# A change to a kernel

A Trainium2 kernel in raw Bass. Each change is traced through the code before it is run; then its result is given, and at the end why.

## The inputs

The reference program's inputs, by name, type and shape:

~~~text
x: float32 [16, 64, 128, 128]
L0_conv_bias: float32 [1, 64, 1, 1]
L0_conv_up_filter: float32 [12, 12]
L0_conv_dn_filter: float32 [12, 12]
L1_conv_ln1_w: float32 [1, 64, 1, 1]
L1_conv_ln1_b: float32 [1, 64, 1, 1]
L1_conv_pw1_w: float32 [128, 64]
L1_conv_pw1_b: float32 [128]
L1_conv_dw_w: float32 [128, 1, 3, 3]
L1_conv_dw_b: float32 [128]
L1_conv_sca_w: float32 [64, 64]
L1_conv_sca_b: float32 [64]
L1_conv_pw2_w: float32 [64, 64]
L1_conv_pw2_b: float32 [64]
L1_conv_ln2_w: float32 [1, 64, 1, 1]
L1_conv_ln2_b: float32 [1, 64, 1, 1]
L1_conv_pw3_w: float32 [128, 64]
L1_conv_pw3_b: float32 [128]
L1_conv_pw4_w: float32 [64, 64]
L1_conv_pw4_b: float32 [64]
L1_conv_beta1: float32 [1, 64, 1, 1]
L1_conv_beta2: float32 [1, 64, 1, 1]
~~~

## The kernel

This version passes the check below. Parts that the changes do not touch are left out, as marked.

~~~python
from contextlib import ExitStack
import concourse.bass as bass
from concourse import mybir
F32 = mybir.dt.float32
F32R = mybir.dt.float32r
BF16 = mybir.dt.bfloat16
I32 = mybir.dt.int32
ALU = mybir.AluOpType
ACT = mybir.ActivationFunctionType
AX = mybir.AxisListType
P = 128
UP = 2 * P
# ... lines 13 to 16 left out
SLOPE = 0.2
# ... lines 18 to 20 left out
def build(nc, x, bias, up_filter, dn_filter, ln1_w, ln1_b, pw1_w, pw1_b, dw_w, dw_b, sca_w, sca_b,
          pw2_w, pw2_b, ln2_w, ln2_b, pw3_w, pw3_b, pw4_w, pw4_b, beta1, beta2, out):
    B, C, H, W = x.shape
    assert (C, H, W) == (64, P, P) and tuple(up_filter.shape) == (TAPS, TAPS)
    IMGS = B * C
    STEPS = IMGS // 2
    HW = H * W
    HALF = HW // 2
    CHUNK_ROWS = 16
    CHUNKS = H // CHUNK_ROWS
    BLOCK_ROWS = 4
# ... lines 32 to 37 stand in the diff
    l0_half = l0_out.rearrange("n (s r) w -> s n (r w)", s=2)
    out_half = out.rearrange("b c (s r) w -> s (b c) (r w)", s=2)
    with ExitStack() as ctx:
        def sb(name, shape, dt=F32):
            return ctx.enter_context(nc.sbuf_tensor(name, shape, dt))
        def sem(name):
            return ctx.enter_context(nc.semaphore(name))
        bank = [ctx.enter_context(nc.psum_tensor(f"bank{i}", [P, 512], F32)) for i in range(8)]
# ... lines 46 to 63 left out
        BAND = 2 * UP
        tap_of = sb("tap_of", [P, BAND], I32)
        res = sb("res", [P, HALF])
        gate = sb("gate", [P, HALF])
        split = sb("split", [P, 2, CHUNK_ROWS + 2, W + 2], F32R)
        paired = sb("paired", [P, 2, CHUNK_ROWS + 2, W + 2], F32R)
        masked = gate[:, 0:PAIRS * BAND].rearrange("p (t o) -> p t o", t=PAIRS)
        t_out = sb("t_out", [P, 2, 2, N])
        part = sb("part", [P, 4, 2, N], F32R)
        tapped = gate[:, PAIRS * BAND:PAIRS * BAND + 9 * P].rearrange("p (t o) -> p t o", t=9)
# ... lines 74 to 81 stand in the diff
            for d in dims.values():
                n *= d
            at = used.get(id(home), 0)
            used[id(home)] = at + n
# ... lines 86 to 100 stand in the diff
        band2 = gate[:, 0:PAIRS * 2 * UP].rearrange("p (s o) -> p s o", s=PAIRS)
        used.clear()
        PADW = W + 6
        raw2 = work(res_home, "p (s m w) -> p s m w", s=2, m=4, w=W)
        x_pad = work(res_home, "p (s m w) -> p s m w", s=2, m=4, w=PADW)
        z_pad = work(res_home, "p (s q r m w) -> p s q r m w", s=2, q=2, r=2, m=4, w=PADW)
        y2 = work(res_home, "p (s m w) -> p s m w", s=2, m=4, w=W)
        rawc = sb("rawc", [P, 2, CHUNK_ROWS + 2, W])
        masked2 = rawc[:, :, :, :].rearrange("p s r w -> p (s r w)")[:, 0:PAIRS * UP].rearrange(
            "p (t o) -> p t o", t=PAIRS)
        bias_bc = rawc[:, :, :, :].rearrange("p s r w -> p (s r w)")[:, PAIRS * UP:PAIRS * UP + IMGS].rearrange(
            "p (b c) -> p b c", b=B)
        w_hi = sb("w_hi", [P, 9, P], F32R)
# ... lines 114 to 117 left out
        t_gate2 = sb("t_gate2", [P, 2, N])
# ... lines 119 to 156 left out
        vector_landed = sem("vector_landed")
        tap_index = sem("tap_index")
        dve_prep = sem("dve_prep")
        pool_prep = sem("pool_prep")
        taps_ready = sem("taps_ready")
        corr_ready = sem("corr_ready")
# ... lines 163 to 180 stand in the diff
        y_stored = [sem(f"y_stored{i}") for i in range(2)]
        rank_known = sem("rank_known")
        g_bands = sem("g_bands")
        g_chain = sem("g_chain")
        g_landed = [sem(f"g_landed{i}") for i in range(2)]
        g_zeroed = sem("g_zeroed")
# ... lines 187 to 193 left out
        pe_prep = sem("pe_prep")
# ... lines 195 to 236 left out
        tgate2_ready = sem("tgate2_ready")
        gate2_ready = sem("gate2_ready")
        pw4_done = sem("pw4_done")
        sum_ready = sem("sum_ready")
        outb_ready = sem("outb_ready")
        out_stored = [sem(f"out_stored{i}") for i in range(2)]
# ... lines 243 to 248 stand in the diff
            for g in range(8):
                step(g, g // 2, g % 4, live(g))
            with eng.Fori(2, STEPS // 4) as i:
                for k in range(4):
                    step(i * 4 + k, i * 2 + k // 2, k, [True] * lags)
            for g in range(STEPS, STEPS + lags - 1):
                step(g, g // 2, g % 4, live(g))
# ... lines 256 to 264 left out
        def by_rank(eng, separable, general):
            eng.wait_ge(rank_known, 1)
            flag = eng.value_load(is_rank1[0:1, 0:1], min_val=0, max_val=1)
            with eng.If(flag > 0):
                separable()
            with eng.Else():
                general()
# ... lines 272 to 288 left out
        PIECES = ((0, 6), (6, 12), (12, CHUNK_ROWS + 2))
        PIECE_AT = ((0,), (1,), (2,), ())
        def ln2_index(b):
            return 2 * b if not (isinstance(b, int) and b == B) else 2 * B - 1
        @block.sync
        def _(sp):
            for f, src in enumerate((up_filter, dn_filter)):
# ... lines 296 to 299 left out
            def load(u, slot, wait):
                if wait:
                    sp.wait_ge(x_biased, u - 1)
                sp.dma_start(raw[:, slot, :, :], x_rows[:, bass.ds(u * 4, 4), :]).then_inc(x_landed[slot], 16)
            def store(u, slot):
                sp.wait_ge(y_ready, u * 2 + 2)
                sp.dma_start(l0_rows[:, bass.ds(u * 4, 4), :], y[:, slot, :, :]).then_inc(y_stored[slot], 16)
            def load_chunk(b, c, slot, wait=True):
# ... lines 308 to 315 left out
                lo = 1 if c == 0 else 0
                n = CHUNK_ROWS + 2 - lo - (1 if c == CHUNKS - 1 else 0)
                row = 0 if c == 0 else c * CHUNK_ROWS - 1
                for s in range(2):
                    sp.dma_start(rawc[64 * s:64 * s + 64, slot, lo:lo + n, :],
# ... lines 321 to 330 left out
            def separable():
# ... lines 332 to 340 left out
                load_first(x_biased, True)
# ... lines 342 to 345 left out
            def general():
                def unit(u, slot, now, before):
                    if now:
                        if not (isinstance(u, int) and u < 2):
# ... lines 350 to 360 left out
            by_rank(sp, separable, general)
# ... lines 362 to 369 left out
            def load_res(b, q):
                if not (isinstance(b, int) and b == 0):
# ... lines 372 to 385 left out
            def batch(b, conv, tail, nxt):
                def stages(*parts):
                    for q in parts if nxt else ():
                        load_stage(b + 1, q)
                def stores(*parts):
                    for q in parts if tail else ():
                        store_out(b - 1, q)
                def residuals(*parts):
                    for q in parts if conv else ():
# ... lines 395 to 427 left out
        def _(pool):
            for lo, n, base, step, per_row in ((0, UP, PAD_LO + 1, -1, 2), (UP, P, PAD_LO, -2, 1),
                                               (UP + P, P, P + PAD_LO, -2, 1)):
                pool.iota(tap_of[:, lo:lo + n], [[step, n]], base=base,
                          channel_multiplier=per_row).then_inc(tap_index, 1)
            pool.iota(diag_of[:, :], [[-1, P]], base=0, channel_multiplier=1).then_inc(tap_index, 1)
            for n, at in enumerate(range(0, P, 32)):
                pool.wait_ge(tap_index, 4 + n)
                pool.iota(part_of[at:at + 32, :], [[0, P]], base=0, channel_multiplier=1).then_inc(tap_index, 1)
# ... lines 437 to 443 left out
            def prep(ins):
                made[0] += 1
                ins.then_inc(pool_prep, 1)
                pool.wait_ge(pool_prep, made[0])
# ... lines 448 to 461 left out
            for n, taps in enumerate(((0, 1, 2), (6, 7, 8), (0, 3, 6), (2, 5, 8), (0,), (2,), (6,), (8,))):
# ... lines 463 to 465 left out
            for at in (32, 64):
                prep(nc.gpsimd.tensor_copy(corr_o[:, at:at + 8], corr_o[:, 0:8]))
# ... lines 468 to 476 left out
            for dst, corners in ((edge_top, (4, 5)), (edge_bottom, (6, 7))):
                for at, n in zip((0, W - 1), corners):
                    prep(where(colsum[:, 0:1], n))
                    prep(nc.gpsimd.tensor_tensor(dst[:, at:at + 1], dst[:, at:at + 1], colsum[:, 0:1], ALU.add))
# ... lines 481 to 483 left out
            pool.wait_ge(filt_landed, 48)
            for b in range(1, B):
                pool.tensor_copy(bias_bc[:, b, :], bias_bc[:, 0, :]).then_inc(bias_spread, 1)
            if B > 1:
                pool.wait_ge(bias_spread, B - 1)
            bias_flat = bias_bc[:, :, :].rearrange("p b c -> p (b c)")
# ... lines 490 to 503 stand in the diff
                pool.wait_ge(g_zeroed, 2)
                def unit(u, slot, now, before):
                    pool.wait_ge(g_landed[slot], (u - slot) * 8 + 16)
                    if not (isinstance(u, int) and u < 2):
                        pool.wait_ge(g_up_done, u * 4 - 4)
                    pool.tensor_tensor(x_pad[:, slot, :, 3:3 + W], raw2[:, slot, :, :],
# ... lines 510 to 512 left out
            by_rank(pool, separable, general)
            pool.memset(split[:, :, :, 0:W + 2:W + 1].bitcast(F32), 0.0).then_inc(pads_zeroed, 1)
            pool.memset(paired[:, :, :, 0:W + 2:W + 1].bitcast(F32), 0.0).then_inc(pads_zeroed, 1)
            pool.wait_ge(pads_zeroed, 2)
            pool.memset(paired[C:P, :, CHUNK_ROWS + 1, :].bitcast(F32), 0.0).then_inc(pads_zeroed, 1)
            pool.wait_ge(pads_zeroed, 3)
            def split_lo(b, c, piece):
                slot, q = c % 2, b * CHUNKS + c
                lo, hi = PIECES[piece]
                if c == 0:
                    lo = max(lo, 1)
# ... lines 524 to 527 left out
                pool.tensor_tensor(split[C:P, slot, lo:hi, 1:W + 1], rawc[C:P, slot, lo:hi, :],
                                   split[C:P, slot, lo:hi, 1:W + 1], ALU.subtract).then_inc(split_done, 1)
                pool.wait_ge(split_done, q * len(PIECES) + piece + 1)
            def tail_lo(source, hi_ready, n, slot, done):
                pool.wait_ge(hi_ready, n + 1)
                pool.tensor_tensor(part[:, slot, 1, :], source, part[:, slot, 0, :],
                                   ALU.subtract).then_inc(done, 1)
# ... lines 535 to 548 left out
                    following = (b, i // BLOCKS + 1) if i < SPLIT_AT else (b + 1, 0)
                    if conv and i < SPLIT_AT or nxt and i >= SPLIT_AT:
                        for piece in PIECE_AT[i % BLOCKS]:
                            split_lo(*following, piece)
                    if tail and conv and 0 <= j - 1 < TAIL:
                        tail_lo(gate2[:, (j - 1) % 2, :], gate2_hi_ready, (b - 1) * TAIL + j - 1,
                                2 + (j - 1) % 2, gate2_parts)
# ... lines 556 to 611 stand in the diff
                                 start=True, stop=True).then_inc(pe_prep, 1)
            pe.wait_ge(corr_ready, 1)
            nc.tensor.matmul(bank[7][:, P:2 * P], corr_o[:, :], ident[:, :], start=True, stop=True)
            nc.tensor.matmul(bank[7][:, 2 * P:3 * P], w_nat[:, 1, :, :].rearrange("p a c -> p (a c)"),
                             ident[:, :], start=True, stop=True)
            for n, dst in ((2, bank[7][:, 3 * P:3 * P + C]), (3, bank[7][:, 3 * P + C:4 * P]), (4, bank[4][:, 0:C])):
                mm = nc.tensor.matmul(dst, w_nat[0:C, n, :, :].rearrange("p a c -> p (a c)"),
                                      ident[0:C, 0:C], start=True, stop=True)
# ... lines 620 to 626 stand in the diff
                def unit(u, slot, now, before):
                    if now:
                        pe.wait_ge(g_biased, u + 1)
                        for q in range(2):
                            for h in range(2):
                                acc = bank[2 * q + h]
                                if not (isinstance(u, int) and u < 1):
                                    pe.wait_ge(g_z_ready, u * 4 - 3 + 2 * q + h)
                                taps = range(q, PAIRS, 2)
                                for t in taps:
                                    at = 3 + (t + q - 6) // 2
                                    mm = nc.tensor.matmul(acc[:, :], band2[:, t, h * P:(h + 1) * P],
                                                          x_pad[:, slot, :, at:at + W],
                                                          start=(t == q), stop=(t == taps[-1]))
                                mm.then_inc(g_up_done, 1)
                    if before:
                        pe.wait_ge(g_z_ready, u * 4)
                        if not (isinstance(u, int) and u < 2):
                            pe.wait_ge(g_y_ready, u - 1)
                        n = 0
                        for t in range(PAIRS):
                            q = (t + 1) % 2
                            at = 3 + (t - 5 - q) // 2
                            for h in range(2):
                                mm = nc.tensor.matmul(bank[4][:, :], band2[:, t, UP + h * P:UP + (h + 1) * P],
                                                      z_pad[:, 1 - slot, q, h, :, at:at + W],
                                                      start=(n == 0), stop=(n == 2 * PAIRS - 1))
                                n += 1
                        mm.then_inc(g_down_done, 1)
                each_unit(pe, unit, True)
            by_rank(pe, separable, general)
            def conv_block(b, i):
# ... lines 659 to 666 left out
                if not (isinstance(b, int) and b == 0 and i < 3):
                    pe.wait_ge(gate_done, n - (1, 1, 4)[i] if i < 3 else n - 2)
                acc = bank[i % 3]
                def window(tile, t):
                    lo = BLOCK_ROWS * j + t // 3
                    return tile[:, slot, lo:lo + BLOCK_ROWS, t % 3:t % 3 + W]
                for t in range(3):
                    nc.tensor.matmul(acc[:, :], w_lo_pair[:, t, :], window(paired, t), start=(t == 0),
                                     stop=False, skip_group_check=True)
                nc.tensor.matmul(acc[:, :], w_lo_col[:, :], col_pair[:, slot, BLOCK_ROWS * j:BLOCK_ROWS * (j + 1), :],
                                 start=False, stop=False, skip_group_check=True)
                nc.tensor.matmul(acc[:, :], w_lo_last[:, :], window(paired, 8), start=False,
                                 stop=False, skip_group_check=True)
                nc.tensor.matmul(acc[:, :].rearrange("p (r w) -> p r w", w=W)[:, :, 0:W:W - 1],
                                 corr_part[:, :], edge_cols[:, :, :], start=False, stop=False,
                                 skip_group_check=True)
                if i == 0:
                    nc.tensor.matmul(acc[:, 0:W], corr_part[:, :], edge_top[:, :], start=False,
                                     stop=False, skip_group_check=True)
                if i == SLOTS - 1:
                    nc.tensor.matmul(acc[:, N - W:N], corr_part[:, :], edge_bottom[:, :],
                                     start=False, stop=False, skip_group_check=True)
                for t in range(9):
                    mm = nc.tensor.matmul(acc[:, :], w_hi[:, t, :], window(split, t), start=False,
                                          stop=(t == 8), skip_group_check=True)
                mm.then_inc(conv_done, 1)
# ... lines 693 to 699 left out
            def three_terms(acc, w, data):
                nc.tensor.matmul(acc[:, :], w[:, 1, :], data[:, 0, :], start=True, stop=False)
                nc.tensor.matmul(acc[:, :], w[:, 0, :], data[:, 0, :], start=False, stop=False)
                return nc.tensor.matmul(acc[:, :], w[:, 0, :], data[:, 1, :], start=False, stop=True)
            def pw2_block(b, j):
                if j >= 2:
                    pe.wait_ge(x2_ready, b * TAIL + j - 1)
                elif not (isinstance(b, int) and b == 0):
                    pe.wait_ge(sum_ready, b * TAIL - 1 + j)
                pe.wait_ge(gate_parts, b * TAIL + j + 1)
                three_terms(bank[3 + j % 2], w2_part, part[:, j % 4, :, :]).then_inc(pw2_done, 1)
            def ffn_block(b, j):
                n = b * TAIL + j
                if j >= 2:
# ... lines 714 to 716 left out
                    three_terms(bank[3 + j % 2], w4_part, part[:, 2 + j % 2, :, :]).then_inc(pw4_done, 1)
                if j < TAIL:
                    pe.wait_ge(x2_parts, n + 1)
                    if not (isinstance(b, int) and b == 0 and j < 1):
                        pe.wait_ge(tgate2_ready, n)
                    three_terms(bank[5], w3_part[:, :, 1, :], part[:, j % 2, :, :]).then_inc(u2_done, 1)
                    if not (isinstance(b, int) and b == 0 and j < 1):
                        pe.wait_ge(gate2_ready, n)
                    three_terms(bank[6], w3_part[:, :, 0, :], part[:, j % 2, :, :]).then_inc(u1_done, 1)
            def batch(b, conv, tail, nxt):
                for i in range(SLOTS):
                    if tail and i == LN2_AT + 2:
                        swap_stats(ln2_index(b))
                    if tail and i == FFN_AT:
                        pe.wait_ge(ln2_ready, b)
                        for o in range(2):
                            mm = nc.tensor.matmul(bank[7][:, 8 + o:9 + o], wbd3[:, o, :], ln2ab[:, 1:2],
                                                  start=True, stop=True)
                        mm.then_inc(b3_done, 1)
# ... lines 736 to 754 left out
        def _(act):
# ... lines 756 to 758 left out
            for n, (src, rows) in enumerate(((pw1_w, P), (pw3_w, P), (pw2_w, C), (pw4_w, C), (sca_w, C))):
                for s in range(2):
                    act.dma_start(w_nat[0:rows, n, s, :], src[:, :]).then_inc(const_landed, 16)
            def col_load(n, src, lo=0):
                for s in range(2):
                    act.dma_start(col[64 * s:64 * s + 64, n:n + 1], src[lo:lo + C, :]).then_inc(vector_landed, 16)
# ... lines 765 to 767 left out
            col_load(SCAB, sca_b.rearrange("(c a) -> c a", a=1))
            col_load(PW2B, pw2_b.rearrange("(c a) -> c a", a=1))
            col_load(LN2W, ln2_w.rearrange(vec4))
            col_load(LN2B, ln2_b.rearrange(vec4))
            col_load(PW3B1, pw3_b.rearrange("(c a) -> c a", a=1))
            col_load(PW3B2, pw3_b.rearrange("(c a) -> c a", a=1), C)
# ... lines 774 to 808 stand in the diff
                    for n in range(4):
                        q, h = n // 2, n % 2
                        act.wait_ge(g_up_done, u * 4 + n + 1)
                        if n == 0 and not (isinstance(u, int) and u < 2):
                            act.wait_ge(g_down_done, u - 1)
                        nc.scalar.activation(z_pad[:, slot, q, h, :, 3:3 + W],
# ... lines 815 to 821 stand in the diff
                lo, hi = (1 if c == 0 else 0), CHUNK_ROWS + (1 if c == CHUNKS - 1 else 2)
                act.wait_ge(chunk_landed[slot], b * (16 * CHUNKS) + (c - slot) * 16 + 32)
                flat = rawc[:, slot, lo:hi, :].rearrange("p r w -> p (r w)")
                nc.scalar.activation(flat, flat, ACT.Identity, bias=ln1ab[:, 1:2],
                                     scale=ln1ab[:, 0:1]).then_inc(chunk_normed, 1)
            def pair_chunk(b, c):
                slot, q = c % 2, b * CHUNKS + c
                lo, hi = (1 if c == 0 else 0), CHUNK_ROWS + (1 if c == CHUNKS - 1 else 2)
                act.wait_ge(chunk_normed, q + 1)
                if not (isinstance(b, int) and b == 0 and c < 2):
                    act.wait_ge(conv_done, (q - 1) * BLOCKS)
                nc.scalar.activation(paired[0:C, slot, lo:hi, 1:W + 1], rawc[0:C, slot, lo:hi, :],
                                     ACT.Copy).then_inc(pair_top, 1)
            def col_chunk(b, c):
                slot = c % 2
                rows = CHUNK_ROWS - (1 if c == CHUNKS - 1 else 0)
                nc.scalar.activation(col_pair[0:C, slot, 0:rows, 1:W], rawc[0:C, slot, 2:2 + rows, 0:W - 1],
                                     ACT.Copy).then_inc(col_lower, 1)
            def gate_block(b, i):
                n = b * SLOTS + i
                act.wait_ge(conv_done, n + 1)
                if not (isinstance(b, int) and b == 0 and i < 2):
# ... lines 844 to 849 left out
            def gate_hi(b, j):
                if j >= 4:
                    act.wait_ge(pw2_done, b * TAIL + j - 3)
                nc.scalar.activation(part[:, j % 4, 0, :], gate[:, j * N:(j + 1) * N],
                                     ACT.Copy).then_inc(gate_hi_ready, 1)
            def x2_hi(b, j):
# ... lines 856 to 858 left out
                nc.scalar.activation(part[:, j % 2, 0, :], res[:, j * N:(j + 1) * N],
                                     ACT.Copy).then_inc(x2_hi_ready, 1)
            def ffn_block(b, j):
                n = b * TAIL + j
                if 1 <= j <= TAIL:
# ... lines 864 to 866 left out
                    nc.scalar.activation(part[:, 2 + (j - 1) % 2, 0, :], gate2[:, (j - 1) % 2, :],
                                         ACT.Copy).then_inc(gate2_hi_ready, 1)
                if j < TAIL:
                    act.wait_ge(u2_done, n + 1)
                    if not (isinstance(b, int) and b == 0 and j < 2):
                        act.wait_ge(gate2_ready, n - 1)
                    nc.scalar.activation(t_gate2[:, j % 2, :], bank[5][:, :], ACT.Identity,
# ... lines 874 to 929 left out
        def _(dve):
            made = [0]
            def prep(ins):
                made[0] += 1
                ins.then_inc(dve_prep, 1)
                dve.wait_ge(dve_prep, made[0])
# ... lines 936 to 949 left out
            prep(nc.vector.tensor_tensor(resid[:, :, :, :], ratio[:, :, :, :], resid[:, :, :, :], ALU.subtract))
# ... lines 951 to 963 left out
            dve.wait_ge(tap_index, 13)
            for a in range(2):
                for lo, hi, f in ((0, UP, 0), (UP, BAND, 1)):
                    for t in range(PAIRS):
                        ins = nc.vector.tensor_scalar(masked[:, t, lo:hi], tap_of[:, lo:hi], float(t),
                                                      pairs[:, 2 * f + a, t:t + 1], ALU.is_equal, ALU.mult)
# ... lines 970 to 977 stand in the diff
                own = slice(64 * s, 64 * s + 64)
                prep(nc.vector.tensor_scalar(wsca[:, own], bank[4][:, 0:C], 1.0 / HW, None, ALU.mult))
            before_paths = made[0]
# ... lines 981 to 986 stand in the diff
                        prep(nc.vector.tensor_copy(w_hi[:, t, :], tap_bank(t)))
# ... lines 988 to 994 stand in the diff
                    for first in (32, 64):
                        for at in range(first, 96, 32):
                            lanes = slice(at, at + 32)
                            prep(nc.vector.tensor_tensor(corr[lanes, :], corr[lanes, :], corr_part[lanes, :],
                                                         ALU.subtract))
                            prep(nc.vector.tensor_copy(corr_part[lanes, :], corr[lanes, :]))
                if n == 5:
                    for s in range(2):
                        lanes, own = slice(64 * s, 64 * s + 64), slice(64 * s, 64 * s + 64)
                        for o in range(2):
                            prep(nc.vector.tensor_copy(wbd3[lanes, o, own],
                                                       bank[7][lanes, 2 * P + C * o:2 * P + C * o + C]))
                        prep(nc.vector.tensor_copy(wbd2[lanes, own], bank[7][lanes, 3 * P:3 * P + C]))
                        prep(nc.vector.tensor_copy(wbd4[lanes, own], bank[7][lanes, 3 * P + C:4 * P]))
                    prep(nc.vector.tensor_copy(w4_part[:, 0, :], wbd4[:, :]))
                    prep(nc.vector.tensor_tensor(w4_part[:, 1, :], wbd4[:, :], w4_part[:, 0, :], ALU.subtract))
                    dve.wait_ge(vector_landed, 16 * 22)
                    prep(nc.vector.tensor_tensor(colsum[:, 1:2], col[:, PW2B:PW2B + 1], col[:, BETA1:BETA1 + 1],
                                                 ALU.mult))
                    prep(nc.vector.scalar_tensor_tensor(out=col[:, OUTB:OUTB + 1], in0=col[:, PW4B:PW4B + 1],
                                                        scalar=col[:, BETA2:BETA2 + 1], in1=colsum[:, 1:2],
# ... lines 1016 to 1047 stand in the diff
                    made2[0] += 1
                    ins.then_inc(g_chain, 1)
                    dve.wait_ge(g_chain, made2[0])
                link(nc.vector.memset(filt_pad[:, :, :, :], 0.0))
                for f in range(2):
                    link(nc.vector.tensor_copy(filt_pad[:, f, 1:TAPS + 1, 1:TAPS + 1], filt[:, f, :, :]))
                    link(nc.vector.tensor_tensor(pairs1[:, f, :, :], filt_pad[:, f, 0:PAIRS, :],
# ... lines 1055 to 1058 left out
                for f in range(2):
                    for s in range(PAIRS):
                        for t in range(PAIRS):
                            ins = nc.vector.tensor_scalar(masked2[:, t, :], tap_of[:, f * UP:(f + 1) * UP],
# ... lines 1063 to 1065 left out
                        link(nc.vector.tensor_reduce(band2[:, s, f * UP:(f + 1) * UP],
                                                     masked2[:, :, :].rearrange("p t o -> p o t"), AX.X, ALU.add))
                dve.sem_inc(g_bands, 1)
                def unit(u, slot, now, before):
# ... lines 1070 to 1076 left out
                    if before:
                        dve.wait_ge(g_down_done, u)
                        if not (isinstance(u, int) and u < 3):
# ... lines 1080 to 1084 left out
                if j == 0:
                    dve.wait_ge(first_landed, 32)
                nc.vector.bn_stats(stats1[:, j, :], gate[:, j * N:(j + 1) * N]).then_inc(bn1_done, 1)
            def separable():
                def step_and_stats(g, u, k, live):
                    step(g, u, k, live)
# ... lines 1091 to 1099 stand in the diff
                    weights_out(n)
                general()
                for j in range(TAIL):
                    bn_first(j)
            by_rank(dve, separable, general_and_stats)
            CHAIN = 9
# ... lines 1106 to 1108 left out
            def norm_coefs(n, w, b_, ab, ready):
# ... lines 1110 to 1117 left out
                link(nc.vector.tensor_tensor(lnt[:, 2:3], mv[:, 0:1], bank[7][:, 0:1], ALU.subtract))
# ... lines 1119 to 1134 left out
            def split_chunk(b, c):
                slot, q = c % 2, b * CHUNKS + c
                lo, hi = (1 if c == 0 else 0), CHUNK_ROWS + (1 if c == CHUNKS - 1 else 2)
                if not (isinstance(b, int) and b == 0 and c < 2):
                    dve.wait_ge(conv_done, (q - 1) * BLOCKS)
                if c == 0:
                    nc.vector.memset(split[:, slot, 0, :].bitcast(F32), 0.0)
                    nc.vector.memset(paired[0:C, slot, 0, :].bitcast(F32), 0.0)
                if c == CHUNKS - 1:
                    nc.vector.memset(split[:, slot, CHUNK_ROWS + 1, :].bitcast(F32), 0.0)
                    nc.vector.memset(paired[0:C, slot, CHUNK_ROWS + 1, :].bitcast(F32), 0.0)
                    nc.vector.memset(paired[C:P, slot, CHUNK_ROWS, :].bitcast(F32), 0.0)
                    nc.vector.memset(col_pair[:, slot, CHUNK_ROWS - 1, :].bitcast(F32), 0.0)
                dve.wait_ge(chunk_normed, q + 1)
                nc.vector.tensor_copy(split[:, slot, lo:hi, 1:W + 1], rawc[:, slot, lo:hi, :]).then_inc(split_hi, 1)
            def pair_chunk(b, c):
                slot, q = c % 2, b * CHUNKS + c
                hi = CHUNK_ROWS + (1 if c == CHUNKS - 1 else 2)
                nc.vector.tensor_copy(paired[C:P, slot, 0:hi - 1, 1:W + 1],
                                      rawc[C:P, slot, 1:hi, :]).then_inc(pair_bottom, 1)
                rows = CHUNK_ROWS - (1 if c == CHUNKS - 1 else 0)
                nc.vector.tensor_copy(col_pair[C:P, slot, 0:rows, :],
                                      rawc[C:P, slot, 2:2 + rows, :]).then_inc(col_upper, 1)
            def gate_block(b, i, tail):
                n = b * SLOTS + i
                half, at = i // TAIL, i % TAIL
                dve.wait_ge(tgate_ready, n + 1)
                if tail and half == 0:
                    dve.wait_ge(gate_parts, (b - 1) * TAIL + at + 1)
                lanes = slice(64 * half, 64 * half + 64)
                nc.vector.scalar_tensor_tensor(
                    out=gate[lanes, at * N:(at + 1) * N], in0=bank[i % 3][0:C, :], scalar=col_o[0:C, 2:3],
                    in1=t_gate[:, i % 2, :], op0=ALU.add, op1=ALU.mult,
                    accum_out=gsum[lanes, at:at + 1]).then_inc(gate_done, 1)
# ... lines 1169 to 1181 left out
            def gate_ffn(b, j):
# ... lines 1183 to 1185 left out
                if not (isinstance(b, int) and b == 0 and j < 2):
                    dve.wait_ge(gate2_parts, n - 1)
                nc.vector.scalar_tensor_tensor(out=gate2[:, j % 2, :], in0=bank[6][:, :],
                                               scalar=bias3[:, 0:1], in1=t_gate2[:, j % 2, :],
                                               op0=ALU.add, op1=ALU.mult).then_inc(gate2_ready, 1)
            def gate_ffn_lo(b, j):
                dve.wait_ge(gate2_hi_ready, b * TAIL + j + 1)
                nc.vector.tensor_tensor(part[:, 2 + j % 2, 1, :], gate2[:, j % 2, :],
                                        part[:, 2 + j % 2, 0, :], ALU.subtract).then_inc(gate2_parts, 1)
            def add_ffn(b, o):
                slot = o // 2 % 2
                dve.wait_ge(pw4_done, b * TAIL + o + 1)
                if o % 2 == 0 and not (isinstance(b, int) and b == 0 and o < 4):
# ... lines 1199 to 1209 left out
            def batch(b, conv, tail, nxt):
                for i in range(SLOTS):
# ... lines 1212 to 1219 left out
                    if tail and i == 0:
# ... lines 1221 to 1226 left out
                        nc.vector.tensor_tensor(w2_part[:, 1, :], wbd2_b[:, :], w2_part[:, 0, :],
                                                ALU.subtract).then_inc(w2_ready, 1)
# ... lines 1229 to 1239 left out
                    if tail and i == LN2_AT + 2:
# ... lines 1241 to 1248 left out
                        nc.vector.tensor_tensor(w3_part[:, 1, :, :], wbd3_b[:, :, :], w3_part[:, 0, :, :],
                                                ALU.subtract).then_inc(w3_ready, 1)
# ... lines 1251 to 1282 left out
~~~

## The check

Each version is built for the chip and then run in the instruction-level simulator with its race detector on. The run must end, and the outputs must be finite and agree with the reference within bounds. A version can fail by a data race, a semaphore race, a deadlock, NaN or inf, wrong values, a read of memory that it has not written, or a refusal by the build. The simulator fills memory that was never written with NaN and refuses most reads of bytes that still belong to an earlier tile.

## Change 1, to the kernel above

~~~diff
--- before.py
+++ after.py
@@ -32,6 +32,11 @@
     BLOCKS = CHUNK_ROWS // BLOCK_ROWS
     N = BLOCK_ROWS * W
     TAIL = HALF // N
+    TILE = P // 2
+    UP_N = W + 6
+    UP_AT = (0, UP - UP_N)
+    DOWN_N = W // 2 + 4
+    DOWN_AT = (0, W - DOWN_N)
     l0_out = nc.dram_tensor("l0_out", [IMGS, H, W], F32, kind="Internal").ap()
     x_rows = x.rearrange("b c h w -> h (b c) w")
     l0_rows = l0_out.rearrange("n h w -> h n w")
@@ -74,8 +79,6 @@
         col_pair = sb("col_pair", [P, 2, CHUNK_ROWS, W], F32R)
         band = t_out[:, :, :, :].rearrange("p a b n -> p (a b n)")[:, 0:2 * BAND].rearrange(
             "p (a o) -> p a o", a=2)
-        band_hi, band_lo = (part[:, s, :, :].rearrange("p h n -> p (h n)").rearrange("p (a o) -> p a o", a=2)
-                            for s in range(2))
         used = {}
         def work(home, pattern, **dims):
             n = 1
@@ -86,15 +89,12 @@
             assert at + n <= home.shape[-1]
             return home[:, at:at + n].rearrange(pattern, **dims)
         res_home = res[:, :]
-        split_home = split[:, :, :, :].rearrange("p s r w -> p (s r w)")
-        paired_home = paired[:, :, :, :].rearrange("p s r w -> p (s r w)")
         raw = work(res_home, "p (s m w) -> p s m w", s=2, m=4, w=W)
         biased = work(res_home, "p (s m w) -> p s m w", s=2, m=4, w=W)
         z = work(res_home, "p (s c m u) -> p s c m u", s=2, c=2, m=2, u=UP)
         y = work(res_home, "p (s m w) -> p s m w", s=2, m=4, w=W)
-        x_hi, x_lo = (work(split_home, "p (s m w) -> p s m w", s=2, m=4, w=W) for _ in range(2))
-        s1_hi, s1_lo = (work(split_home, "p (s m u) -> p s m u", s=2, m=2, u=UP) for _ in range(2))
-        s3_hi, s3_lo = (work(paired_home, "p (s r n) -> p s r n", s=2, r=2, n=2 * W) for _ in range(2))
+        s1 = work(res_home, "p (s m u) -> p s m u", s=2, m=2, u=UP)
+        s3 = work(res_home, "p (s k m h) -> p s k m h", s=2, k=2, m=2, h=H)
         filt_pad = sb("filt_pad", [P, 2, TAPS + 2, TAPS + 2])
         pairs2 = sb("pairs2", [P, 2, PAIRS, PAIRS])
         pairs1 = sb("pairs1", [P, 2, PAIRS, TAPS + 2])
@@ -163,18 +163,17 @@
         consts_ready = sem("consts_ready")
         bias_spread = sem("bias_spread")
         bands_ready = sem("bands_ready")
+        taps_staged = sem("taps_staged")
         x_landed = [sem(f"x_landed{i}") for i in range(2)]
         x_biased = sem("x_biased")
-        x_hi_ready = sem("x_hi_ready")
-        x_split = sem("x_split")
         s1_done = sem("s1_done")
-        s1_hi_ready = sem("s1_hi_ready")
         s1_out = sem("s1_out")
+        s1_top = sem("s1_top")
+        s2_top = sem("s2_top")
         s2_done = sem("s2_done")
         z_scaled = sem("z_scaled")
         z_ready = sem("z_ready")
         s3_done = sem("s3_done")
-        s3_hi_ready = sem("s3_hi_ready")
         s3_out = sem("s3_out")
         s4_done = sem("s4_done")
         y_ready = sem("y_ready")
@@ -243,6 +242,8 @@
         block = ctx.enter_context(nc.Block())
         def tap_bank(t):
             return bank[5 + t // 4][:, t % 4 * P:t % 4 * P + P]
+        def tap_staged(t):
+            return t_gate2[:, t // 4, t % 4 * P:t % 4 * P + P] if t < 8 else tap_bank(t)
         def each_step(eng, step, lags):
             def live(g):
                 return [0 <= g - lag < STEPS for lag in range(lags)]
@@ -490,14 +491,12 @@
             def separable():
                 def unit(u, slot, now, before):
                     pool.wait_ge(x_landed[slot], (u - slot) * 8 + 16)
+                    if not (isinstance(u, int) and u < 2):
+                        pool.wait_ge(s1_done, u * 2 - 2)
                     pool.tensor_tensor(biased[:, slot, :, :], raw[:, slot, :, :],
                                        bias_flat[:, bass.ds(u * 4, 4)].unsqueeze(2).to_broadcast([P, 4, W]),
                                        ALU.add).then_inc(x_biased, 1)
-                    pool.wait_ge(x_hi_ready, u + 1)
-                    pool.tensor_tensor(x_lo[:, slot, :, :], biased[:, slot, :, :], x_hi[:, slot, :, :],
-                                       ALU.subtract).then_inc(x_split, 1)
                 each_unit(pool, unit, False)
-                pool.wait_ge(s4_done, STEPS)
             def general():
                 pool.memset(x_pad[:, :, :, :], 0.0).then_inc(g_zeroed, 1)
                 pool.memset(z_pad[:, :, :, :, :, :], 0.0).then_inc(g_zeroed, 1)
@@ -556,56 +555,82 @@
             each_batch(pool, batch)
         @block.tensor
         def _(pe):
-            def parts(t, a, lo, n):
-                return t[:, a, lo:lo + n]
+            def z_bank(par, c):
+                return bank[(1, 5)[par] + c]
+            def up_rows(half, kk, m):
+                slot, pos = kk // 2, 2 * (kk % 2) + m
+                rows, at = slice(TILE * half, TILE * half + TILE), UP_AT[half]
+                return nc.tensor.matmul(bank[0][:, m * UP + at:m * UP + at + UP_N], biased[rows, slot, pos, :],
+                                        band[rows, 0, at:at + UP_N], start=(m == 0 and half == 0),
+                                        stop=(half == 1), skip_group_check=True)
+            def up_cols(half, par, c, m):
+                rows, at = slice(TILE * half, TILE * half + TILE), UP_AT[half]
+                return nc.tensor.matmul(z_bank(par, c)[:, m * UP + at:m * UP + at + UP_N],
+                                        s1[rows, par, m, c * P:(c + 1) * P], band[rows, 1, at:at + UP_N],
+                                        start=(m == 0 and half == 0), stop=(half == 1), skip_group_check=True)
+            def down(acc, data, a, k, start, stop):
+                at = DOWN_AT[k]
+                for cols in range(0, P, TILE):
+                    mm = nc.tensor.matmul(acc[cols:cols + TILE, at:at + DOWN_N], data[:, cols:cols + TILE],
+                                          band[:, a, UP + k * P + at:UP + k * P + at + DOWN_N],
+                                          start=start, stop=stop, skip_group_check=True)
+                return mm
             def step(g, u, k, live):
+                top, bottom = (k - 1) % 2, k % 2
+                if live[0]:
+                    if k % 2 == 0:
+                        pe.wait_ge(x_biased, u + 1)
+                    if not (isinstance(g, int) and g < 1):
+                        pe.wait_ge(s1_out, g)
+                    up_rows(0, k, 0)
                 if live[2]:
-                    h, kk = g - 2, (k - 2) % 4
-                    slot, pos = kk // 2, 2 * (kk % 2)
-                    if kk % 2 == 0:
-                        pe.wait_ge(x_split, u)
+                    pe.wait_ge(s2_top, g - 1)
+                    up_cols(1, bottom, 0, 0)
+                if live[0]:
+                    up_rows(0, k, 1).then_inc(s1_top, 1)
+                if live[2]:
+                    up_cols(1, bottom, 0, 1).then_inc(s2_done, 1)
+                if live[1]:
+                    pe.wait_ge(s1_out, g)
+                    if not (isinstance(g, int) and g < 3):
+                        pe.wait_ge(z_ready, g * 2 - 4)
+                    up_cols(0, top, 0, 0)
+                if live[2]:
+                    up_cols(1, bottom, 1, 0)
+                if live[1]:
+                    up_cols(0, top, 0, 1)
+                if live[2]:
+                    up_cols(1, bottom, 1, 1).then_inc(s2_done, 1)
+                if live[1]:
+                    up_cols(0, top, 1, 0)
+                if live[0]:
+                    pe.wait_ge(s1_top, g + 1)
+                    up_rows(1, k, 0)
+                if live[1]:
+                    up_cols(0, top, 1, 1).then_inc(s2_top, 1)
+                if live[0]:
+                    up_rows(1, k, 1).then_inc(s1_done, 1)
+                if live[4]:
+                    h, par = g - 4, k % 2
+                    pe.wait_ge(s3_out, h + 1)
                     if not (isinstance(h, int) and h < 1):
-                        pe.wait_ge(s1_out, h)
+                        pe.wait_ge(y_ready, h)
                     for m in range(2):
-                        for n, (xp, wp) in enumerate(((x_hi, band_lo), (x_hi, band_hi), (x_lo, band_hi))):
-                            mm = nc.tensor.matmul(bank[0][:, m * UP:(m + 1) * UP], xp[:, slot, pos + m, :],
-                                                  parts(wp, 0, 0, UP), start=(m == 0 and n == 0),
-                                                  stop=(n == 2), skip_group_check=True)
-                    mm.then_inc(s1_done, 1)
+                        for r in range(2):
+                            mm = down(bank[4][:, m * W:(m + 1) * W], s3[:, par, r, m, :], 1, r,
+                                      m == 0 and r == 0, r == 1)
+                    mm.then_inc(s4_done, 1)
                 if live[3]:
                     h, par = g - 3, (k - 3) % 2
-                    pe.wait_ge(s1_out, h + 1)
-                    for c in range(2):
-                        if not (isinstance(h, int) and h < 1):
-                            pe.wait_ge(z_ready, h * 2 - 1 + c)
-                        for n, (wp, dp) in enumerate(((band_lo, s1_hi), (band_hi, s1_hi), (band_hi, s1_lo))):
-                            mm = nc.tensor.matmul(bank[1 + c][:, :], parts(wp, 1, c * P, P),
-                                                  dp[:, par, :, :].rearrange("p m u -> p (m u)"),
-                                                  start=(n == 0), stop=(n == 2))
-                        mm.then_inc(s2_done, 1)
-                if live[4]:
-                    h, par = g - 4, k % 2
                     pe.wait_ge(z_ready, h * 2 + 2)
                     if not (isinstance(h, int) and h < 1):
                         pe.wait_ge(s3_out, h)
-                    acc = bank[3][:, :].rearrange("p (r m w) -> p r m w", r=2, m=2)
                     for n in range(8):
                         r, m, c = n // 4, n // 2 % 2, n % 2
-                        mm = nc.tensor.matmul(acc[:, r, m, :], z[:, par, c, m, r * P:(r + 1) * P],
-                                              parts(band, 1, UP + c * P, P),
-                                              start=(n == 0), stop=(c == 1), skip_group_check=True)
+                        at = (r * 2 + m) * H
+                        mm = down(bank[3][:, at:at + H], z[:, par, c, m, r * P:(r + 1) * P], 0, c,
+                                  n == 0, c == 1)
                     mm.then_inc(s3_done, 1)
-                if live[5]:
-                    h, par = g - 5, (k - 5) % 2
-                    pe.wait_ge(s3_out, h + 1)
-                    if not (isinstance(h, int) and h < 1):
-                        pe.wait_ge(y_ready, h)
-                    for r in range(2):
-                        for n, (wp, dp) in enumerate(((band_lo, s3_hi), (band_hi, s3_hi), (band_hi, s3_lo))):
-                            mm = nc.tensor.matmul(bank[4][:, 0:2 * W], parts(wp, 0, UP + r * P, P),
-                                                  dp[:, par, r, :], start=(r == 0 and n == 0),
-                                                  stop=(r == 1 and n == 2))
-                    mm.then_inc(s4_done, 1)
             pe.wait_ge(taps_ready, 1)
             for t in range(9):
                 nc.tensor.matmul(tap_bank(t), tapped[:, t, :], ident[:, :],
@@ -620,7 +645,8 @@
             mm.then_inc(pe_prep, 1)
             def separable():
                 pe.wait_ge(bands_ready, 1)
-                each_step(pe, step, 6)
+                pe.wait_ge(taps_staged, 2)
+                each_step(pe, step, 5)
             def general():
                 pe.wait_ge(g_bands, 1)
                 pe.wait_ge(g_zeroed, 2)
@@ -774,35 +800,26 @@
             col_load(PW4B, pw4_b.rearrange("(c a) -> c a", a=1))
             col_load(BETA1, beta1.rearrange(vec4))
             col_load(BETA2, beta2.rearrange(vec4))
+            act.wait_ge(pe_prep, 9)
+            for n in range(2):
+                nc.scalar.activation(t_gate2[:, n, :], bank[5 + n][:, :], ACT.Copy).then_inc(taps_staged, 1)
             def step(g, u, k, live):
-                if live[0] and k % 2 == 0:
-                    act.wait_ge(x_biased, u + 1)
-                    if not (isinstance(u, int) and u < 2):
-                        act.wait_ge(s1_done, u * 2 - 2)
-                    nc.scalar.activation(x_hi[:, k // 2, :, :], biased[:, k // 2, :, :],
-                                         ACT.Copy).then_inc(x_hi_ready, 1)
+                def scale_up(c):
+                    h, par = g - 2, k % 2
+                    act.wait_ge(s2_done, h * 2 + 1 + c)
+                    if c == 0 and not (isinstance(h, int) and h < 2):
+                        act.wait_ge(s3_done, h - 1)
+                    nc.scalar.activation(z[:, par, c, :, :].rearrange("p m u -> p (m u)"),
+                                         bank[(1, 5)[par] + c][:, :], ACT.Copy, scale=SLOPE).then_inc(z_scaled, 1)
                 if live[2]:
-                    h, par = g - 2, k % 2
-                    act.wait_ge(s1_done, h + 1)
-                    if not (isinstance(h, int) and h < 2):
-                        act.wait_ge(s2_done, h * 2 - 2)
-                    nc.scalar.activation(s1_hi[:, par, :, :].rearrange("p m u -> p (m u)"), bank[0][:, :],
-                                         ACT.Copy).then_inc(s1_hi_ready, 1)
-                if live[3]:
-                    h, par = g - 3, (k - 3) % 2
                     for c in range(2):
-                        act.wait_ge(s2_done, h * 2 + 1 + c)
-                        if c == 0 and not (isinstance(h, int) and h < 2):
-                            act.wait_ge(s3_done, h - 1)
-                        nc.scalar.activation(z[:, par, c, :, :].rearrange("p m u -> p (m u)"),
-                                             bank[1 + c][:, :], ACT.Copy, scale=SLOPE).then_inc(z_scaled, 1)
-                if live[4]:
-                    h, par = g - 4, k % 2
-                    act.wait_ge(s3_done, h + 1)
-                    if not (isinstance(h, int) and h < 2):
-                        act.wait_ge(s4_done, h - 1)
-                    nc.scalar.activation(s3_hi[:, par, :, :].rearrange("p r n -> p (r n)"), bank[3][:, :],
-                                         ACT.Copy).then_inc(s3_hi_ready, 1)
+                        scale_up(c)
+                if live[0]:
+                    act.wait_ge(s1_done, g + 1)
+                    if not (isinstance(g, int) and g < 2):
+                        act.wait_ge(s2_done, g * 2 - 2)
+                    nc.scalar.activation(s1[:, k % 2, :, :].rearrange("p m u -> p (m u)"), bank[0][:, :],
+                                         ACT.Copy).then_inc(s1_out, 1)
             def general():
                 act.wait_ge(g_zeroed, 2)
                 def unit(u, slot, now, before):
@@ -815,7 +832,7 @@
                                              bank[n][:, :].rearrange("p (m w) -> p m w", w=W),
                                              ACT.Copy, scale=SLOPE).then_inc(g_scaled, 1)
                 each_unit(act, unit, False)
-            by_rank(act, lambda: each_step(act, step, 6), general)
+            by_rank(act, lambda: each_step(act, step, 5), general)
             act.wait_ge(consts_ready, 1)
             def norm_chunk(b, c):
                 slot = c % 2
@@ -970,8 +987,6 @@
                     prep(ins)
                 prep(nc.vector.tensor_reduce(band[:, a, :], masked[:, :, :].rearrange("p t o -> p o t"),
                                              AX.X, ALU.add))
-            prep(nc.vector.tensor_copy(band_hi[:, :, :], band[:, :, :]))
-            prep(nc.vector.tensor_tensor(band_lo[:, :, :], band[:, :, :], band_hi[:, :, :], ALU.subtract))
             dve.sem_inc(bands_ready, 1)
             dve.wait_ge(pe_prep, 10)
             for s in range(2):
@@ -981,6 +996,7 @@
             OUT_PARTS = 6
             def weights_out(n):
                 if n == 0:
+                    dve.wait_ge(taps_staged, 2)
                     prep(nc.vector.memset(w_lo_last[:, :].bitcast(F32), 0.0))
                 for t in (2 * n, 2 * n + 1):
                     if t < 9:
@@ -988,7 +1004,7 @@
                         lanes = slice(C, P) if t in (3, 4, 5, 7) else slice(0, C)
                         low = (w_lo_pair[lanes, t % 3, :] if t < 6 else w_lo_col[lanes, :] if t < 8
                                else w_lo_last[lanes, :])
-                        prep(nc.vector.tensor_tensor(low, tap_bank(t)[lanes, :], w_hi[lanes, t, :], ALU.subtract))
+                        prep(nc.vector.tensor_tensor(low, tap_staged(t)[lanes, :], w_hi[lanes, t, :], ALU.subtract))
                 if n == 4:
                     prep(nc.vector.tensor_copy(corr[:, :], bank[7][:, P:2 * P]))
                     prep(nc.vector.tensor_copy(corr_part[:, :], corr[:, :]))
@@ -1016,32 +1032,29 @@
                                                         op0=ALU.mult, op1=ALU.add))
                     dve.sem_inc(consts_ready, 1)
             def step(g, u, k, live):
+                def leaky_up(c):
+                    h, par = g - 2, k % 2
+                    dve.wait_ge(z_scaled, h * 2 + 1 + c)
+                    zc = z[:, par, c, :, :].rearrange("p m u -> p (m u)")
+                    nc.vector.tensor_tensor(zc, zc, bank[(1, 5)[par] + c][:, :], ALU.max).then_inc(z_ready, 1)
                 if live[2]:
-                    h, par = g - 2, k % 2
-                    dve.wait_ge(s1_hi_ready, h + 1)
-                    nc.vector.tensor_tensor(s1_lo[:, par, :, :].rearrange("p m u -> p (m u)"), bank[0][:, :],
-                                            s1_hi[:, par, :, :].rearrange("p m u -> p (m u)"),
-                                            ALU.subtract).then_inc(s1_out, 1)
-                if live[3]:
-                    h, par = g - 3, (k - 3) % 2
                     for c in range(2):
-                        dve.wait_ge(z_scaled, h * 2 + 1 + c)
-                        zc = z[:, par, c, :, :].rearrange("p m u -> p (m u)")
-                        nc.vector.tensor_tensor(zc, zc, bank[1 + c][:, :], ALU.max).then_inc(z_ready, 1)
+                        leaky_up(c)
                 if live[4]:
-                    h, par = g - 4, k % 2
-                    dve.wait_ge(s3_hi_ready, h + 1)
-                    nc.vector.tensor_tensor(s3_lo[:, par, :, :].rearrange("p r n -> p (r n)"), bank[3][:, :],
-                                            s3_hi[:, par, :, :].rearrange("p r n -> p (r n)"),
-                                            ALU.subtract).then_inc(s3_out, 1)
-                if live[5]:
-                    h, kk = g - 5, (k - 5) % 4
+                    h, kk = g - 4, k % 4
                     slot, pos = kk // 2, 2 * (kk % 2)
                     dve.wait_ge(s4_done, h + 1)
                     if kk % 2 == 0 and not (isinstance(h, int) and h < 4):
                         dve.wait_ge(y_stored[slot], (h - kk) * 4)
                     nc.vector.tensor_copy(y[:, slot, pos:pos + 2, :].rearrange("p m w -> p (m w)"),
                                           bank[4][:, 0:2 * W]).then_inc(y_ready, 1)
+                if live[3]:
+                    h, par = g - 3, (k - 3) % 2
+                    dve.wait_ge(s3_done, h + 1)
+                    if not (isinstance(h, int) and h < 2):
+                        dve.wait_ge(s4_done, h - 1)
+                    nc.vector.tensor_copy(s3[:, par, :, :, :].rearrange("p k m h -> p (k m h)"),
+                                          bank[3][:, :]).then_inc(s3_out, 1)
             def general():
                 made2 = [0]
                 def link(ins):
@@ -1091,9 +1104,9 @@
                     if isinstance(g, int) and 2 <= g < 2 + OUT_PARTS:
                         weights_out(g - 2)
                     if isinstance(g, int) and g >= STEPS:
-                        for j in range(4 * (g - STEPS), min(4 * (g - STEPS) + 4, TAIL)):
+                        for j in range(6 * (g - STEPS), min(6 * (g - STEPS) + 6, TAIL)):
                             bn_first(j)
-                each_step(dve, step_and_stats, 6)
+                each_step(dve, step_and_stats, 5)
             def general_and_stats():
                 made[0] = before_paths
                 for n in range(OUT_PARTS):
~~~

### Trace

1. Hunks in order.
 - Constants: TILE = 64, UP_N = 134, UP_AT = (0, 122), DOWN_N = 68, DOWN_AT = (0, 60).
 - band_hi/band_lo and the hi/lo work tiles in split and paired go; s1 and s3 enter res.
 - Semaphores: taps_staged, s1_top and s2_top arrive; x_hi_ready, x_split, s1_hi_ready and s3_hi_ready leave.
 - tap_staged(t) names t_gate2 for t < 8, else tap_bank.
 - Pool: the s1_done wait moves in, x_lo and the last s4_done wait go.
 - PE: z moves to banks 1, 2 for par 0 and banks 5, 6 for par 1; row and column tiles; five lags; a taps_staged wait.
 - ScalarE: banks 5 and 6 are copied to t_gate2; scale_up and the s1 copy replace the splits.
 - VectorE: band splits go; weights_out gets a wait, and its `low` subtraction reads tap_staged; step is rewritten; statistics go six per trailing step.

2. Space in res: raw 1024, biased 1024, z 2048, y 1024, s1 1024, s3 1024 give 7168 fp32 of HALF = 8192. The assertion in `work` holds.

3. Layout. up_rows gives out[w, u] from biased[h, w] and band[h, u]. up_cols contracts w with band a=1, giving z[u, v]. The first down call contracts u with a=0 and yields [v, h], matching s3 (k, m, h). The second contracts v with a=1 and yields [h, w], which y expects. Windows 0:134 and 122:256 cover 256 columns; 0:68 and 60:128 cover 128. The orientation is consistent.

4. PSUM flags. In bank 0, m=0 half=0 has start; m=1 half=0 finds clear bits and overwrites; half=1 adds in columns 122:134 and overwrites beyond. Each down call emits two column tiles with the same start, each clearing its own two quadrants. The Trainium skill's PSUM page clears bits per bank and written quadrant, so this closes.

5. Do different row tiles write one bank at once? up_rows(1) follows `pe.wait_ge(s1_top, g + 1)`, whose increment is on the last half-0 matmul. up_cols(1, bottom) follows s2_top ≥ g-1, covering its half-0 matmuls. Between them, top and bottom use different z banks and up_rows uses bank 0. The next up_rows(0) waits s1_out ≥ g, after half 1 was evacuated. The full-row down matmuls use banks 3 and 4. No shared bank remains.

6. Counts. Pool at u=2 waits s1_done ≥ 2: steps 0 and 1 have read slot 0. ScalarE at g=2 waits s2_done ≥ 2, so s1 slot 0 is free. PE at g=3 writes z bank par 0 again (h=2) after z_ready ≥ 2, both leaky results of h=0. At general g the value 2g-4 equals 2(g-3)+2. ScalarE scale_up h=2 waits s3_done ≥ 1. VectorE s3 h=2 waits s4_done ≥ 1. These values match reuse by two.

7. Can they deadlock? PE step g needs s1_out g from ScalarE step g-1, z_ready 2(g-3)+2 from VectorE step g-1 and s3_out g-3 from VectorE step g-1. ScalarE step g needs s2_done and s1_done from PE step g; within PE, nothing before those increments waits on ScalarE step g. Trailing steps number 4, with 24 statistics places for TAIL = 16. No cycle shows.

8. Removed Pool wait: the following memsets touch split and paired, which the separable path no longer uses, so losing `pool.wait_ge(s4_done, STEPS)` opens nothing there.

9. Tap banks. tap_bank(t) is bank 5 for t = 0..3 and bank 6 for t = 4..7. ScalarE waits pe_prep ≥ 9, then copies `bank[5 + n][:, :]` to t_gate2, incrementing taps_staged. PE's `pe.wait_ge(taps_staged, 2)` lets banks 5 and 6 be reused as z_bank(1, c). Does any reader of the old contents remain after that point?

10. weights_out has two tap reads. The diff moves only one: `low, tap_staged(t)[lanes, :], w_hi[lanes, t, :]`. The line between the hunks stands unchanged: `prep(nc.vector.tensor_copy(w_hi[:, t, :], tap_bank(t)))`. Old line 987 lies outside the hunks 981-986 and 988-994, and the shift goes from 15 to 16 consistently around it. So VectorE still reads banks 5 and 6 for w_hi, during the steps: weights_out(0) at g=2, through weights_out(3) at g=5 for t = 6, 7.

11. PE timing. At g=2, k=2, top = 1: `up_cols(0, top, 0, 0)` and then `(0, 1)` write bank 5, columns 0:134 and 256:390. Its gate is s1_out ≥ 2; z_ready is skipped since g < 3. VectorE at g=2 first waits z_scaled ≥ 2, hence s2_done ≥ 2, whose matmul is issued after those two writes. Matmuls complete in program order per the Trainium skill's TensorE page, so these bank 5 writes are actually ordered before the w_hi copy. The copy of tap 0 therefore reads upsample data in columns 0:128, not weights.

12. Are later writes ordered against that copy? At g=3, bottom = 1: `up_cols(1, bottom, 0, 0)` writes bank 5 columns 122:256 after s2_top ≥ 2 only, plus the earlier s1_out ≥ 3. s1_out 3 comes from ScalarE, which waits s1_done ≥ 3 and s2_done ≥ 2; none of these depends on VectorE's weights_out(0). Tap 1 is read at columns 128:256 of bank 5. So a TensorE write and a VectorE read of the same bytes have no order. The later z_ready ≥ 2 wait at g=3 comes after this matmul, and z_ready 2 is incremented before weights_out(0) anyway. The new `dve.wait_ge(taps_staged, 2)` orders only the staging copy.

13. Bank 6 is overwritten too: at g=2 `up_cols(0, top, 1, 0)` is issued before s2_top, and at g=3 the half-1 writes follow, while taps 4..7 are read at g=4 and 5. tap 8 in bank 7 is untouched. The general path uses banks 0 to 4, so its tap reads stay valid; the fault is in the separable path. Which rank the check's filters have is not printed, though the separable path is the one being reworked.

14. Forecast: the w_hi copy from banks 5 and 6 overlaps unordered TensorE writes, met early at steps 2 and 3 under the race detector. Wrong w_hi values would follow behind it at the output comparison. The race, a PSUM bank conflict included, is ranked first.

Verdict before the run: it fails with a data race (chance of passing: 4 in 100).

### Result

The version failed with a data race.

~~~text
PsumBankConflict: PSUM bank conflict (core 0): PE WRITE(bank5) and the earlier DVE READ(bank5) both use PSUM bank 5, partitions 0-31, and nothing orders them: the earlier instruction is DVE instruction #80 and engine PE is only synchronized with DVE instructions through #74.
Prior Instruction I-8860 : DVE TensorCopy wait:S[dve_prep]>=29 out=[dt.float32r@w_hi_set:[[1152, 128], [1, 128]]] in=[dt.float32@bank5_set:[[512, 128], [1, 128]]]  update:S[dve_prep]++1
Current Instruction I-2293 :  PE Matmult wait:S[s2_top]>=2 out=[dt.float32@bank5_set+122:[[512, 128], [1, 134]]] in=[dt.float32@t_out_set+131706:[[2048, 64], [1, 134]], dt.float32@res_set+529920:[[8192, 64], [1, 128]]] start_tensor_calc=False stop_tensor_calc=True tile_size=(64, 128) tile_position=(64, 0) 
~~~

## Trying a fix

Step 12 found this fault. DVE #80 is the `w_hi` copy from `tap_bank(t)` in bank 5; the PE write at column 122, waiting `s2_top` >= 2, is `up_cols(1, bottom, 0, 0)` at g=3. The copy must read `tap_staged(t)`, as the `low` subtraction already does.

~~~diff
--- before.py
+++ after.py
@@ -1001,5 +1001,5 @@
                 for t in (2 * n, 2 * n + 1):
                     if t < 9:
-                        prep(nc.vector.tensor_copy(w_hi[:, t, :], tap_bank(t)))
+                        prep(nc.vector.tensor_copy(w_hi[:, t, :], tap_staged(t)))
                         lanes = slice(C, P) if t in (3, 4, 5, 7) else slice(0, C)
                         low = (w_lo_pair[lanes, t % 3, :] if t < 6 else w_lo_col[lanes, :] if t < 8
~~~

Taps 0 to 7 then come from `t_gate2`, filled before PE may reuse banks 5 and 6, and `weights_out(0)` already waits `taps_staged` >= 2 on either path. Tap 8 stays in bank 7, which the steps do not touch. ScalarE rewrites `t_gate2` only after `consts_ready`. No count or space changes. The remaining risk is a later fault hidden behind this stop, such as a row-tile conflict or a left-out reader of the tap banks. Chance of passing: 88 in 100.

The patched version passed the check.

The patched version passes, so the simulator finds no later fault behind the first; it was not run on a chip. The patch cures the fault: the `w_hi` copy takes taps 0 to 7 from `t_gate2`, as the `low` subtraction does, behind a wait that change 1 already had. It adds no wait and gives up no part of the change. No other printed line reads the taps from banks 5 and 6 after the staging.

## Why change 1 failed

The rule that decides the case comes from the message: two engines may not use one PSUM bank and partition quadrant with nothing ordering them. Before the change, the matmuls of the separable steps used banks 0 to 4 only, which protected the tap copy.

The Trainium skill's PSUM page says that such accesses, when they overlap in time, raise an error and that colliding reads return wrong data, so a chip is exposed too.

The trace in hindsight. The forecast was right about the data race. Steps 10 and 12 decide the case and hold: the unmoved read, and the unordered write at g=3. Step 12 names the bytes of tap 1, columns 128:256, while the reported read is of tap 0, which shares columns 122:128 with that write.

The wrong `w_hi` values that step 14 expects at the output comparison were never reached, since the run stopped at the race. `low` subtracts the same `w_hi` from the staged tap, so the low part may make up some of the error; its size is not settled.

The passing run of the patched version bears out, in the simulator, the counts, flags, row tiles and absence of deadlock in steps 4 to 7, and the removed Pool wait of step 8. The bank 6 reads of step 13 went through the same line, so the patch moved them too.

To carry over. When a change reuses PSUM banks after staging their contents elsewhere, list every reader of the old banks and check that each either reads the staged copy or is ordered before the first new write.
